# A change to a kernel

A Trainium2 kernel in raw Bass. Each change is traced through the code before it is run; then its result is given, and at the end why.

## The inputs

From the reference program:

~~~python
kernel_name = 'mk_adaln_d2_jaxref_r8_ace0a3'
~~~

The reference program's inputs, by name, type and shape:

~~~text
L0_attn_x: float32 [1, 1024, 512]
L0_attn_A_log: float32 [512, 16]
L0_attn_D: float32 [512]
L0_attn_x_proj_w: float32 [48, 512]
L0_attn_dt_proj_w: float32 [512, 16]
L0_attn_dt_proj_b: float32 [512]
L0_ffn_base_W: float32 [512, 512]
L0_ffn_base_b: float32 [512]
L0_ffn_router_W: float32 [15, 512]
L0_ffn_router_b: float32 [15]
L0_ffn_A: float32 [8, 16, 512]
L0_ffn_B: float32 [8, 512, 16]
L0_ffn_expert_map: int32 [15]
L0_c: float32 [1, 512]
L0_wmod: float32 [512, 3072]
L1_attn_w_attn: float32 [512, 1536]
L1_attn_b_attn: float32 [1536]
L1_attn_w_proj: float32 [512, 512]
L1_attn_b_proj: float32 [512]
L1_ffn_w_gate: float32 [1376, 512]
L1_ffn_w_up: float32 [1376, 512]
L1_ffn_w_down: float32 [512, 1376]
L1_c: float32 [1, 512]
L1_wmod: float32 [512, 3072]
~~~

## The kernel

This version passes the check below. Parts that the changes do not touch are left out, as marked.

~~~python
import math
from contextlib import ExitStack
import numpy as np
import concourse.bass as bass
from concourse import mybir
SQRT_HALF = 0.5 ** 0.5
P = 128
T, D = 1024, 512
NT, DC = T // P, D // P
HALF = 512
NS, RANK = 16, 16
E, R, NR = 8, 16, 15
NH, HD = 32, 16
GH = 4
NG = NH // GH
INTER = 1376
IC = (INTER + P - 1) // P
EPS = 1e-5
QK_ORDER = (0, 4, 1, 5, 2, 6, 3, 7)
QK_FIRST = 2
V_FIRST = 1
LEAD = 12
MAGIC = 12582912.0
LOW = -3e38
ATT_K = 96
ATT_R = 3
ATT_A = 24
ATT_S = ATT_K + ATT_A
ATT_ALL = ATT_S + ATT_R
PARTS_Q = (0, 0, 1, 1, 0, 2)
PARTS_K = (0, 1, 0, 1, 2, 0)
# ... lines 32 to 35 left out
ALU = mybir.AluOpType
ACT = mybir.ActivationFunctionType
AX = mybir.AxisListType.X
UNITS = (
# ... lines 40 to 49 left out
NU = len(UNITS)
FU = NU * GH
U_A = 3
SUNITS = tuple(u for i in range(NT) for u in
               [(None, i, kb) for kb in range(i // 4 * 4, i + 1)] + [(j, i, 0) for j in range(GH) if i >= 4])
SU = len(SUNITS)
assert SU == FU
S_ALL = NG * SU
S_PRO = SU + LEAD
T_AT = 4
S_RING, S_POS, T_POS = [], [], []
for n_ in range(S_ALL + 1):
    if (n_ % SU == T_AT and n_ > SU) or n_ == S_ALL:
        T_POS.append(len(S_RING))
        S_RING.append(("T", len(T_POS) - 1))
# ... lines 65 to 67 left out
C_BANK, B_BANK, DA_BANK = 4, 5, 6
def program(nc, a, out):
    ctx = ExitStack()
    with ctx:
        KB = 1024
        base = 16512
        def at(name, kb, shape, dt=F32, off=0):
            return nc.alloc_sbuf_tensor_at(name, shape, dt, offset=base + int(kb * KB) + off)
        x_tok = at("x_tok", 0, [P, NT, D])
        xn = at("xn", 16, [P, 2, D])
# ... lines 78 to 81 left out
        def tiny(name, shape, dt=F32):
            n = int(np.prod(shape[1:])) * (2 if dt == BF16 else 4)
            t = nc.alloc_sbuf_tensor_at(name, shape, dt, offset=base + small[0])
            small[0] += (n + 31) // 32 * 32
            assert small[0] <= 30 * KB
            return t
# ... lines 88 to 97 left out
        mv = tiny("mv", [P, NT, 2])
        veps = tiny("veps", [P, NT])
        rstd = tiny("rstd", [P, NT])
        mhalf = tiny("mhalf", [P, NT])
        nA = tiny("nA", [P, DC * NS])
        dtb = tiny("dtb", [P, DC])
        Dp = tiny("Dp", [P, DC])
        bqk = tiny("bqk", [P, 8])
        state = tiny("state", [P, DC * NS])
        wrk = at("wrk", 30, [P, 512])
        F_AT, H_AT, WP_AT, G_AT = 32, 80, 96, 104
        wmod = at("wmod", F_AT, [P, DC, 6 * D])
        wg = at("wg", F_AT, [P, DC, INTER])
        wu = at("wu", F_AT, [P, DC, INTER], off=DC * INTER * 4)
        OT = at("OT", F_AT + 43, [P, T])
        hT = at("hT", H_AT, [P, DC, T])
        AO = at("AO", H_AT, [P, NT, D])
        wproj = at("wproj", WP_AT, [P, DC, D])
        wbase = at("wbase", G_AT, [P, DC, D])
        war = at("war", G_AT + 8, [P, DC, E * R + NR])
        wlb = at("wlb", G_AT + 8, [P, D], off=2304)
        xpw = at("xpw", G_AT + 8, [P, DC, 64], off=2304 + 2048)
        dtw = at("dtw", G_AT + 8, [RANK, D], off=2304 + 2048 + 1024)
        wattn = at("wattn", G_AT + 16, [P, DC, 3 * D])
        dtT = at("dtT", G_AT + 40, [P, DC, T])
        uT = at("uT", G_AT + 56, [P, DC, T])
        RG = G_AT + 72
        sp_log = at("sp_log", RG, [P, DC, HALF])
        sp_exp = at("sp_exp", RG + 8, [P, DC, HALF])
        sp_w = at("sp_w", RG + 16, [P, DC, HALF])
        dBx = at("dBx", RG + 8, [P, DC, HALF])
        hs = at("hs", RG, [P, DC, HALF])
        hC = at("hC", RG + 16, [P, DC, HALF])
        C_sb = at("C_sb", RG + 24, [P, 2, HALF])
        dtin = at("dtin", RG + 24, [RANK, T])
        BCs = at("BCs", WP_AT + 4, [96, T], BF16)
        zb = at("zb", WP_AT + 6, [P, HALF], BF16)
        mid = at("mid", 16, [2 * NS, T], BF16)
        bcf = at("bcf", WP_AT, [2 * NS, T])
        lgt = at("lgt", RG, [P, NT, NR])
        prb = at("prb", RG + 1, [P, NT, NR])
        cmpg = at("cmpg", RG + 2, [P, NT, NR, NR])
        cmpe = at("cmpe", RG + 10, [P, NT, NR, NR])
        rank = at("rank", RG + 18, [P, NT, NR])
        wexp = at("wexp", RG + 19, [P, NT, E])
        lower = at("lower", RG + 20, [P, NR, NR])
        onehot = at("onehot", RG + 21, [P, E, NR])
        eidx = at("eidx", RG + 22, [P, E, NR])
        emapi = at("emapi", RG + 23, [P, NR], I32)
        emapf = at("emapf", RG + 23, [P, NR], F32, off=64)
        rb = at("rb", RG + 23, [P, NR], F32, off=128)
        rsum8 = at("rsum8", RG + 23, [P, 4, NT], F32, off=256)
        hw = at("hw", G_AT + 40, [P, NT, P])
        hwT = at("hwT", G_AT + 44, [P, T])
        yst = at("yst", G_AT + 48, [P, 2, D])
        bbc = at("bbc", G_AT + 52, [P, D])
        qkf = at("qkf", G_AT + 40, [P, 2, HALF])
        qkp = at("qkp", G_AT + 44, [P, 3, 3, HALF], BF16)
        vbc = at("vbc", 16, [P, D])
        V = at("V", G_AT + 70, [P, NT, NH, 32])
        prob = at("prob", G_AT, [P, 4, GH, HALF])
        stack = [at("stack0", G_AT + 54, [P, 2, GH, T], BF16), at("stack1", F_AT + 22, [P, 2, GH, T], BF16),
                 at("stack2", G_AT + 32, [P, 2, GH, T], BF16)]
        negm = at("negm", G_AT + 102, [P, P], BF16)
        mrow = at("mrow", 30, [P, NT, GH, NT])
        rr = at("rr", 31, [P, GH * NT])
        rd = at("rd", 31, [GH * NT, P], off=128)
        r3 = at("r3", G_AT + 53, [GH * NT, 3, P], BF16)
        rec = at("rec", 31, [P, 2, 4, GH], off=640)
        AOT = at("AOT", G_AT, [P, DC, T])
        bpc = at("bpc", 18, [P, D])
        f_e = at("f_e", G_AT, [P, 2, HALF])
        f_r = at("f_r", G_AT + 4, [P, 2, HALF])
        f_y = at("f_y", G_AT + 8, [P, 2, HALF])
        f_s = at("f_s", G_AT + 12, [P, 2, HALF])
        f_a = at("f_a", G_AT + 16, [P, 2, HALF])
        f_m = at("f_m", G_AT + 20, [P, 2, HALF])
        wd = at("wd", G_AT + 24, [P, IC, D])
        inter = at("inter", G_AT + 46, [P, IC, T], BF16)
        wdp = at("wdp", G_AT + 68, [P, 3, IC, D], BF16)
        ps = ctx.enter_context(nc.psum_tensor("ps", [P, 8, HALF], F32))
        parts_dram = nc.dram_tensor("parts_dram", (3, 2 * D, T), BF16, kind="Internal").ap()
        sems = {}
        def sem(name):
            if name not in sems:
                sems[name] = ctx.enter_context(nc.semaphore(name))
            return sems[name]
        for n in ("in_c in_x in_id in_misc in_l0 in_lf in_attn in_proj in_gate in_up in_down wd_p0 wd_p1 wd_p2 wd_r0 wd_r1 in_att "
                  "c_exp c_silu mod_acc mod_prod mod_mm mod_done mod_rest negA setup "
                  "ln_ve ln_rstd ln_norm ln_tr ln_hT "
                  "xp_mm xp_dt xp_bc dt_mm sp_e sp_w sp_act sp_lo sp_dve sp_free "
                  "b_mm c_mm c_evac da_done dbx_done scan_done st_done hc_done sum_done y_done ym yt "
                  "x0 ar_mm r_soft r_exp hw_done hw_tr hw_evac f0_mm f0_y x1 x1pre bias0 "
                  "qk_mm qk_evac qk_split v_mm v_done "
                  "s_mm m_done r_part rec_done r_rdy rt_mm rt_evac st_mm exp_done pv_done ot_evac ot_tr ao_done v_ones "
                  "aot_tr aot_evac pj_mm pj_y x2 x2pre bias1 "
                  "g_mm f_exp f_sgn f_y0 f_out dn_mm dn_y0 dn_sgn dn_y dn_done out_dma dchain pchain achain").split():
            sem(n)
        in_wm = [[sem(f"in_wm{l}{k}") for k in range(DC)] for l in range(2)]
        qk_wr = [sem(f"qk_wr{i}") for i in range(3)]
        stk = [sem(f"stk{i}") for i in range(3)]
        rrow = [sem(f"rrow{i}") for i in range(3)]
        S = sems
        block = ctx.enter_context(nc.Block())
        def half(h):
            return slice(h * HALF, (h + 1) * HALF)
        def tile(t):
            return slice(t * P, (t + 1) * P)
        def s_steps(t, k):
            return max(0, S_PRO * ((t - V_FIRST) * DC + k + 1) // ((NT - V_FIRST) * DC))
        def scan_turns(eng, body):
            for h in range(2):
                body(h, 0, h == 0, False)
                with eng.Fori(1, NS // 2 - 1) as m:
                    body(h, m, False, False)
                body(h, NS // 2 - 1, False, True)
        def M_of(i):
            return min(P, INTER - (i % IC) * P)
        @block.sync
        def _(sp):
            def load(dst, src, s):
                sp.dma_start(dst, src).then_inc(s, 16)
            load(cc[:], a["c"], S["in_c"])
# ... lines 221 to 246 left out
            def load_rows(s):
                for j in range(GH):
                    load(stack[s][ATT_K:ATT_S, 0, j, :].bitcast(U16), a["qconst"], S["in_att"])
                    load(stack[s][ATT_S:ATT_ALL, 1, j, :].bitcast(U16), a["kones"], S["in_att"])
# ... lines 251 to 255 left out
            def load_stack(g):
                for a_ in range(2):
                    pair = slice(2 * a_, 2 * a_ + 2)
                    for o, order in ((0, PARTS_Q), (1, PARTS_K)):
                        for b, part in enumerate(order):
                            at_ = o * D + (g * GH + a_ * 2) * HD
                            load(stack[g % 3][16 * b:16 * b + 16, o, pair, :],
                                 parts_dram[part, at_:at_ + 2 * HD, :].rearrange("(h d) t -> d h t", d=HD), stk[g % 3])
                    load(stack[g % 3][ATT_K:ATT_S, 1, pair, :].bitcast(U16),
                         a["alibi"][g * GH + 2 * a_:g * GH + 2 * a_ + 2, :, :].rearrange("h r t -> r h t"), stk[g % 3])
            for i in range(16):
# ... lines 267 to 273 left out
                for part in range(3):
                    sp.dma_start(parts_dram[part, ob * P:(ob + 1) * P, half(h)], qkp[:, i % 3, part, :]) \
                      .then_inc(qk_wr[i % 3], 16)
            for i in range(3):
                sp.wait_ge(qk_wr[i], 16 * 3 * len(range(i, 16, 3)))
            def load_shift(g):
                sp.wait_ge(S["rt_evac"], g + 1)
                for r in range(3):
                    load(stack[g % 3][ATT_S + r:ATT_S + r + 1, 0, :, :]
                         .rearrange("o h (i c) -> o (h i) c", c=P), r3[:, r, :], rrow[g % 3])
# ... lines 284 to 303 left out
        def _(pool):
            n = [0]
            def link(ins):
                n[0] += 1
                ins.then_inc(S["pchain"], 1)
                pool.wait_ge(S["pchain"], n[0])
            pool.memset(ones[:], 1.0).then_inc(S["setup"], 1)
            pool.memset(zb[:], 0.0).then_inc(S["setup"], 1)
            pool.memset(state[:], 0.0).then_inc(S["setup"], 1)
            link(pool.memset(mhalf[:], -0.5))
            def ln_rstd(l, h):
                pool.wait_ge(S["ln_ve"], 2 * l + h + 1)
                pool.tensor_tensor(rstd[:, 4 * h:4 * h + 4], veps[:, 4 * h:4 * h + 4], mhalf[:, 0:4], ALU.pow) \
                    .then_inc(S["ln_rstd"], 1)
            def pre_add(l, s, row):
                for t in range(NT):
                    pool.wait_ge(S["ln_norm"], NT * l + t + 1)
                    pool.tensor_tensor(x_tok[:, t, :], x_tok[:, t, :], row, ALU.add).then_inc(S[s], 1)
            ln_rstd(0, 0)
            ln_rstd(0, 1)
            for i in range(2 * DC):
                h, c = i // DC, i % DC
                if c == 0:
                    for c_ in range(DC):
                        pool.wait_ge(S["sp_e"], DC * h + c_ + 1)
                        pool.tensor_tensor(uT[:, c_, half(h)], sp_exp[:, c_, :], uT[:, c_, half(h)], ALU.subtract) \
                            .then_inc(S["sp_lo"], 1)
                pool.wait_ge(S["sp_dve"], i + 1)
                link(pool.tensor_tensor(dtT[:, c, half(h)], dtT[:, c, half(h)], sp_log[:, c, :], ALU.add))
                pool.tensor_tensor(uT[:, c, half(h)], dtT[:, c, half(h)], hT[:, c, half(h)], ALU.mult) \
                    .then_inc(S["sp_free"], 1)
            pool.wait_ge(S["sp_free"], 2 * DC)
            def scan(h, m, first_, last):
                for o in range(2):
                    N = m * 2 + (16 * h + o)
                    pool.wait_ge(S["c_evac"], N + 1)
                    for c in range(DC):
                        pool.wait_ge(S["scan_done"], N * DC + (c + 1))
                        if not (first_ and o == 0):
                            pool.wait_ge(S["sum_done"], N * DC + (c - 3))
                        pool.tensor_tensor(hC[:, c, :], hs[:, c, :], C_sb[:, o, :], ALU.mult) \
                            .then_inc(S["hc_done"], 1)
            scan_turns(pool, scan)
            ln_rstd(1, 0)
            ln_rstd(1, 1)
            pool.wait_ge(S["bias0"], 16 * 5 + 1)
            pre_add(1, "x1pre", bbc[:])
            pool.wait_ge(S["mod_prod"], 2)
            link(pool.tensor_tensor(wmod[:, 0, :], wmod[:, 0, :], wmod[:, 1, :], ALU.add))
            pool.wait_ge(S["mod_prod"], DC)
            link(pool.tensor_tensor(wmod[:, 2, :], wmod[:, 2, :], wmod[:, 3, :], ALU.add))
            pool.tensor_tensor(wmod[:, 0, :], wmod[:, 0, :], wmod[:, 2, :], ALU.add).then_inc(S["mod_acc"], 1)
            ln_rstd(2, 0)
            ln_rstd(2, 1)
            pool.wait_ge(S["x1"], NT)
            pool.memset(V[:, :, :, HD:32], 1.0).then_inc(S["v_ones"], 1)
            pool.wait_ge(S["bias1"], 16 * 2 + 1)
            pre_add(2, "x2pre", bpc[:])
            ln_rstd(3, 0)
            ln_rstd(3, 1)
            for i in range(IC + 1):
                for part, k in ((0, i), (1, i - 1)):
                    if 0 <= k < IC:
                        M = M_of(k)
                        pool.wait_ge(S[f"wd_p{part}"], k + 1)
                        pool.tensor_tensor(wd[0:M, k, :], wd[0:M, k, :], wdp[0:M, part, k, :], ALU.subtract) \
                            .then_inc(S[f"wd_r{part}"], 1)
        @block.scalar
        def _(act):
            n = [0]
            def link(ins):
                n[0] += 1
                ins.then_inc(S["achain"], 1)
                act.wait_ge(S["achain"], n[0])
            A_ = act.activation
            act.preload_act_table_set("natural_log_exp_and_others")
            act.wait_ge(S["in_c"], 16)
            A_(ce[:], cc[:], ACT.Exp, scale=-1.0).then_inc(S["c_exp"], 1)
            def ln_out(l, layer, jshift, jscale, halves=(0, 1)):
                for h in halves:
                    act.wait_ge(S["ln_tr"], NT * l + 4 * h + 4)
                    if h == 0:
                        act.wait_ge(S["mod_done"], layer + 1)
                    for c in range(DC):
                        A_(hT[:, c, half(h)], ps[:, 4 * h + c, :], ACT.Identity,
                           scale=modc[:, layer, jscale, c:c + 1], bias=modc[:, layer, jshift, c:c + 1]) \
                            .then_inc(S["ln_hT"], 1)
            act.wait_ge(S["in_misc"], 16 * 6)
            A_(nA[:], nA[:], ACT.Exp).then_inc(S["negA"], 1)
            ln_out(0, 0, 0, 1)
            for h in range(2):
                for c in range(DC):
                    i = DC * h + c
                    act.wait_ge(S["dt_mm"], i + 1)
                    if h:
                        act.wait_ge(S["sp_free"], c + 1)
                    link(A_(sp_log[:, c, :], ps[:, 4 * h + c, :], ACT.Abs, bias=dtb[:, c:c + 1]))
                    link(A_(sp_exp[:, c, :], sp_log[:, c, :], ACT.Exp, scale=-1.0))
                    A_(uT[:, c, half(h)], sp_exp[:, c, :], ACT.Square, scale=SQRT_HALF).then_inc(S["sp_e"], 1)
                for c in range(DC):
                    act.wait_ge(S["sp_w"], DC * h + c + 1)
                    A_(sp_log[:, c, :], sp_w[:, c, :], ACT.Ln).then_inc(S["sp_act"], 1)
            act.wait_ge(S["sp_free"], 2 * DC)
            act.wait_ge(S["negA"], 2)
            def scan(h, m, first_, last):
                for o in range(2):
                    N = m * 2 + (16 * h + o)
                    act.wait_ge(S["c_mm"], N + 1)
                    if not first_:
                        act.wait_ge(S["hc_done"], N * DC - 4)
                    A_(C_sb[:, o, :], ps[:, C_BANK, :], ACT.Copy).then_inc(S["c_evac"], 1)
                    for c in range(DC):
                        if not (first_ and o == 0 and c < 2):
                            act.wait_ge(S["scan_done"], N * DC + (c - 1))
                        A_(ps[:, DA_BANK + c % 2, :], dtT[:, c, half(h)], ACT.Exp,
                           scale=nA[:, bass.ds(m * 2 + (o + c * NS), 1)]).then_inc(S["da_done"], 1)
            scan_turns(act, scan)
            ln_out(1, 0, 3, 4)
            for k in range(DC):
                act.wait_ge(in_wm[1][k], 16)
                A_(wmod[:, k, :], wmod[:, k, :], ACT.Identity, scale=sc[:, 1, k:k + 1]).then_inc(S["mod_prod"], 1)
            act.wait_ge(S["r_soft"], 1)
            A_(prb[:], lgt[:], ACT.Exp).then_inc(S["r_exp"], 1)
            for b in range(2):
                act.wait_ge(S["hw_tr"], 4 * b + 4)
                A_(hwT[:, half(b)], ps[:, b, :], ACT.Copy).then_inc(S["hw_evac"], 1)
            ln_out(2, 1, 0, 1, (0,))
            for i in range(16):
                if i == QK_FIRST:
                    ln_out(2, 1, 0, 1, (1,))
                act.wait_ge(S["qk_mm"], i + 1)
                if i >= 2:
                    act.wait_ge(S["qk_split"], i - 1)
                ob = QK_ORDER[i % 8]
                A_(qkf[:, i % 2, :], ps[:, i % 4, :], ACT.Identity, bias=bqk[:, ob:ob + 1],
                   scale=1.0 / HD if ob < DC else 1.0).then_inc(S["qk_evac"], 1)
            def evacuate(g, b):
                act.wait_ge(S["pv_done"], g * NU + (U_A + 1 if b == 0 else NU))
                if g:
                    act.wait_ge(S["ot_tr"], 2 * (g - 1) + b + 1)
                A_(OT[:, half(b)], ps[:, 6 + b, :], ACT.Copy).then_inc(S["ot_evac"], 1)
            for F in range(NG * FU):
                g, f = F // FU, F % FU
                u, j = F // GH, F % GH
                act.wait_ge(S["st_mm"], F + 1)
                if j == 0 and u >= 4:
                    act.wait_ge(S["pv_done"], u - 3)
                A_(prob[:, u % 4, j, :], ps[:, 3 + F % 3, :], ACT.Exp).then_inc(S["exp_done"], 1)
                if g and f == 4:
                    evacuate(g - 1, 1)
                if f == 20:
                    evacuate(g, 0)
            evacuate(NG - 1, 1)
            for h in range(2):
                act.wait_ge(S["aot_tr"], 4 * h + 4)
                for c in range(DC):
                    A_(AOT[:, c, half(h)], ps[:, 4 * h + c, :], ACT.Copy).then_inc(S["aot_evac"], 1)
            ln_out(3, 1, 3, 4, (0,))
            for i in range(2 * IC):
# ... lines 463 to 465 left out
                M = min(P, INTER - ib * P)
                for part in range(3):
                    k = i - part
                    if 0 <= k < IC:
                        if part == 0 and k == 0:
                            act.wait_ge(S["in_down"], 32)
                        if part:
                            act.wait_ge(S[f"wd_r{part - 1}"], k + 1)
                        A_(wdp[0:M_of(k), part, k, :], wd[0:M_of(k), k, :], ACT.Copy).then_inc(S[f"wd_p{part}"], 1)
                act.wait_ge(S["g_mm"], i + 1)
                if i >= 2:
                    act.wait_ge(S["f_y0"], i - 1)
                link(A_(f_e[0:M, s, :], ps[0:M, 2 * s, :], ACT.Exp, scale=-1.0))
                link(A_(f_e[0:M, s, :], f_e[0:M, s, :], ACT.Ln, bias=1.0))
                A_(f_e[0:M, s, :], f_e[0:M, s, :], ACT.Exp, scale=-1.0).then_inc(S["f_exp"], 1)
                act.wait_ge(S["f_y0"], i + 1)
                if i >= 2:
                    act.wait_ge(S["f_out"], i - 1)
                A_(f_s[0:M, s, :], f_y[0:M, s, :], ACT.Sign).then_inc(S["f_sgn"], 1)
            for t in range(NT):
                act.wait_ge(S["dn_y0"], t + 1)
                if t >= 2:
                    act.wait_ge(S["dn_y"], t - 1)
                A_(f_s[:, t % 2, :], f_y[:, t % 2, :], ACT.Sign).then_inc(S["dn_sgn"], 1)
        @block.tensor
        def _(pe):
            mm = pe.matmul
            def ln_transpose(l, h):
                for t in range(4 * h, 4 * h + 4):
                    pe.wait_ge(S["ln_norm"], NT * l + t + 1)
                    for c in range(DC):
                        ins = pe.transpose(ps[:, 4 * h + c, (t % 4) * P:(t % 4 + 1) * P],
                                           xn[:, t % 2, c * P:(c + 1) * P], identf[:])
                    ins.then_inc(S["ln_tr"], 1)
            def modulations(layer, cols, rows, bank):
                pe.wait_ge(S["mod_acc"], layer + 1)
                for j in cols:
                    for c in range(DC):
                        ins = mm(ps[:, bank, j * DC + c:j * DC + c + 1], wmod[:, 0, j * D + c * P:j * D + (c + 1) * P],
                           ones[:, 0:1], start=True, stop=True)
                for r, j in enumerate(rows):
                    ins = mm(ps[:, bank + 1 + r, :], ones[:], wmod[:, 0, j * D:(j + 1) * D], start=True, stop=True)
                ins.then_inc(S["mod_mm"], 1)
            pe.wait_ge(S["in_id"], 16)
            pe.wait_ge(S["setup"], 3)
            ln_transpose(0, 0)
            modulations(0, (0, 1), (), 6)
            pe.wait_ge(S["mod_done"], 1)
            ln_transpose(0, 1)
            pe.wait_ge(S["in_l0"], 32)
            for h in range(2):
                pe.wait_ge(S["ln_hT"], 4 * h + 4)
                for k in range(DC):
                    ins = mm(ps[0:64, 4 * h, :], xpw[:, k, :], hT[:, k, half(h)], start=(k == 0), stop=(k == DC - 1))
                ins.then_inc(S["xp_mm"], 1)
                pe.wait_ge(S["xp_dt"], h + 1)
                for c in range(DC):
                    mm(ps[:, 4 * h + c, :], dtw[:, c * P:(c + 1) * P], dtin[:, half(h)], start=True, stop=True) \
                        .then_inc(S["dt_mm"], 1)
            pe.wait_ge(S["sp_dve"], 2)
            pe.wait_ge(S["sp_e"], 2)
            modulations(0, (2, 3, 4), (5,), 0)
            def broadcast(h, n, guarded):
                if guarded:
                    pe.wait_ge(S["dbx_done"], n * DC + 16 * h * DC)
                mm(ps[:, B_BANK, :], sel[:, bass.ds(n, 1)].to_broadcast([96, P]), BCs[:, half(h)],
                   start=True, stop=True).then_inc(S["b_mm"], 1)
                if guarded:
                    pe.wait_ge(S["c_evac"], n + 16 * h)
                mm(ps[:, C_BANK, :], sel[:, bass.ds(n + NS, 1)].to_broadcast([96, P]), BCs[:, half(h)],
                   start=True, stop=True).then_inc(S["c_mm"], 1)
            def scan(h, m, first_, last):
                if isinstance(m, int) and m == 0:
                    if h == 0:
                        pe.wait_ge(S["in_misc"], 16 * 6)
                        pe.wait_ge(S["xp_bc"], 2)
                        pe.wait_ge(S["sp_dve"], 2 * DC)
                        pe.wait_ge(S["sp_act"], 2 * DC)
                        pe.wait_ge(S["mod_rest"], 1)
                    else:
                        pe.wait_ge(S["x0"], 4)
                    for c in range(DC):
                        mm(ps[:, c, :], zb[:, 0:P], zb[:], start=True, stop=False, skip_group_check=True)
                    broadcast(h, 0, h > 0)
                for o in range(2):
                    N = m * 2 + (16 * h + o)
                    for c in range(DC):
                        if c == 1 and not (last and o == 1):
                            broadcast(h, m * 2 + (1 + o), True)
                        pe.wait_ge(S["hc_done"], N * DC + (c + 1))
                        mm(ps[:, c, :], identf[:], hC[:, c, :], start=False, stop=False,
                           skip_group_check=True).then_inc(S["sum_done"], 1)
                if last:
                    for c in range(DC):
                        ins = mm(ps[:, c, :], zb[:, 0:P], zb[:], start=False, stop=True, skip_group_check=True)
                    ins.then_inc(S["y_done"], 1)
                    pe.wait_ge(S["ym"], 4 * h + 4)
                    for t in range(4):
                        for c in range(DC):
                            ins = pe.transpose(ps[:, t, c * P:(c + 1) * P],
                                               dtT[:, c, (4 * h + t) * P:(4 * h + t + 1) * P], identf[:])
                        ins.then_inc(S["yt"], 1)
            scan_turns(pe, scan)
            pe.wait_ge(S["x0"], NT)
# ... lines 570 to 578 left out
            def base_out(t):
                for k in range(DC):
                    mm(ps[:, 4 + t % 4, :], hT[:, k, tile(t)], wbase[:, k, :], start=(k == 0), stop=False)
            def lora_out(t):
                mm(ps[:, 4 + t % 4, :], hwT[:, tile(t)], wlb[:], start=False, stop=True).then_inc(S["f0_mm"], 1)
            for t in range(4):
                base_out(t)
# ... lines 586 to 600 left out
            for i in range(16):
# ... lines 602 to 608 left out
                for k in range(DC):
                    ins = mm(ps[:, i % 4, :], wattn[:, k, ob * P:(ob + 1) * P], hT[:, k, half(h)],
                             start=(k == 0), stop=(k == DC - 1))
                ins.then_inc(S["qk_mm"], 1)
            def ring_free(pos):
                if pos >= 3:
                    what, k = S_RING[pos - 3]
                    if what == "S":
                        pe.wait_ge(S["m_done"], k + 1)
                    else:
                        pe.wait_ge(S["rt_evac"], k + 1)
            def shift_transpose(g):
                ring_free(T_POS[g])
                pe.wait_ge(S["r_rdy"], g + 1)
                pe.transpose(ps[0:GH * NT, T_POS[g] % 3, 0:P], rr[:], identf[:]).then_inc(S["rt_mm"], 1)
            def scores(n):
                g, (j, i, kb) = n // SU, SUNITS[n % SU]
                if n % SU == T_AT and g:
                    shift_transpose(g - 1)
                if n % SU == 0:
# ... lines 629 to 634 left out
                if j is None:
                    for j_ in range(GH):
                        ins = mm(ps[:, bank, tile(j_)], qk[0:ATT_S, 0, j_, tile(i)], qk[0:ATT_S, 1, j_, tile(kb)],
                                 start=True, stop=kb < i)
                        if kb == i:
                            ins = mm(ps[:, bank, tile(j_)], negm[:], identb[:], start=False, stop=True)
                else:
                    ins = mm(ps[:, bank, :], qk[0:ATT_S, 0, j, tile(i)], qk[0:ATT_S, 1, j, 0:HALF], start=True, stop=True)
                ins.then_inc(S["s_mm"], 1)
            def transposed_scores(F):
# ... lines 645 to 651 left out
                for kb, q0, w, col in UNITS[u]:
                    diag = q0 == kb * P
                    ins = mm(ps[:, bank, col:col + w], qk[0:ATT_ALL, 1, j, tile(kb)], qk[0:ATT_ALL, 0, j, q0:q0 + w],
                             start=True, stop=not diag)
                    if diag:
                        ins = mm(ps[:, bank, col:col + P], identb[:], negm[:], start=False, stop=True)
                ins.then_inc(S["st_mm"], 1)
            def weighted_values(U, piece):
                g, u = U // NU, U % NU
                if piece == 0:
                    if u == 0 and g:
                        pe.wait_ge(S["ao_done"], 2 * g - 1)
                    if u == 2 and g:
                        pe.wait_ge(S["ao_done"], 2 * g)
                    pe.wait_ge(S["exp_done"], GH * (U + 1))
                kb, q0, w, col = UNITS[u][piece]
                b = q0 // HALF
                for j in range(GH):
                    ins = mm(ps[32 * j:32 * j + 32, 6 + b, q0 % HALF:q0 % HALF + w],
                             V[:, kb, g * GH + j, :], prob[:, U % 4, j, col:col + w],
                             start=(kb == 0), stop=(u == NU - 1 or (u == U_A and b == 0)), skip_group_check=True)
                if piece == len(UNITS[u]) - 1:
                    ins.then_inc(S["pv_done"], 1)
            def back(g, b):
                pe.wait_ge(S["ot_evac"], 2 * g + b + 1)
                for t in range(4):
                    ins = pe.transpose(ps[:, 6 + b, tile(t)], OT[:, (4 * b + t) * P:(4 * b + t + 1) * P], identf[:])
                ins.then_inc(S["ot_tr"], 1)
# ... lines 680 to 695 left out
            for F in range(NG * FU):
# ... lines 697 to 702 left out
                transposed_scores(F)
                if U >= 0 and 0 <= j - 2 < len(UNITS[U % NU]):
                    weighted_values(U, j - 2)
                if g and f == 8:
                    back(g - 1, 1)
                if f == 24:
# ... lines 709 to 720 left out
            for t in range(NT):
                pe.wait_ge(S["aot_evac"], 4 if t < 4 else 8)
                for k in range(DC):
                    ins = mm(ps[:, t, :], AOT[:, k, tile(t)], wproj[:, k, :], start=(k == 0), stop=(k == DC - 1))
# ... lines 725 to 729 left out
            for i in range(2 * IC):
# ... lines 731 to 734 left out
                M = M_of(i)
# ... lines 736 to 738 left out
                for b, w in ((0, wg), (1, wu)):
                    for k in range(DC):
                        ins = mm(ps[0:M, 2 * s + b, :], w[:, k, ib * P:ib * P + M], hT[:, k, half(h)],
                                 start=(k == 0), stop=(k == DC - 1))
                ins.then_inc(S["g_mm"], 1)
            pe.wait_ge(S["wd_p2"], IC)
            for t in range(NT):
# ... lines 746 to 748 left out
                for k in range(IC):
                    M = M_of(k)
                    for part in range(3):
                        ins = mm(ps[:, 4 + t % 4, :], inter[0:M, k, tile(t)], wdp[0:M, part, k, :],
                                 start=(k == 0 and part == 0), stop=(k == IC - 1 and part == 2))
                ins.then_inc(S["dn_mm"], 1)
        @block.vector
        def _(v):
            n = [0]
            def link(ins):
                n[0] += 1
                ins.then_inc(S["dchain"], 1)
                v.wait_ge(S["dchain"], n[0])
            ts, tt, stt = v.tensor_scalar, v.tensor_tensor, v.scalar_tensor_tensor
            def ln_stats(tiles):
                for t in tiles:
                    v.bn_stats(stats[:, t, :], x_tok[:, t, :]).then_inc(S["dchain"], 1)
                    n[0] += 1
            def ln_var(h):
                v.wait_ge(S["dchain"], n[0])
                for t in range(4 * h, 4 * h + 4):
                    v.bn_aggr(mv[:, t, :], stats[:, t, :]).then_inc(S["dchain"], 1)
                    n[0] += 1
                v.wait_ge(S["dchain"], n[0])
                ts(veps[:, 4 * h:4 * h + 4], mv[:, 4 * h:4 * h + 4, 1], EPS, None, ALU.add).then_inc(S["ln_ve"], 1)
            def ln_norm(l, h):
                v.wait_ge(S["ln_rstd"], 2 * l + h + 1)
                for t in range(4 * h, 4 * h + 4):
                    if not (l == 0 and t < 2):
                        v.wait_ge(S["ln_tr"], NT * l + t - 1)
                    ts(xn[:, t % 2, :], x_tok[:, t, :], mv[:, t, 0:1], rstd[:, t:t + 1], ALU.subtract, ALU.mult) \
                        .then_inc(S["ln_norm"], 1)
            def mod_sum(layer):
                v.wait_ge(in_wm[layer][0], 16)
                link(ts(wmod[:, 0, :], wmod[:, 0, :], sc[:, layer, 0:1], None, ALU.mult))
                for k in range(1, DC):
                    v.wait_ge(in_wm[layer][k], 16)
                    ins = stt(wmod[:, 0, :], wmod[:, k, :], sc[:, layer, k:k + 1], wmod[:, 0, :], ALU.mult, ALU.add)
                    if k < DC - 1:
                        link(ins)
                ins.then_inc(S["mod_acc"], 1)
            def gate(dst, src, tmp):
                link(ts(tmp, src, 0.0, 2.0, ALU.is_ge, ALU.mult))
                link(stt(dst, tmp, 1.0, src, ALU.subtract, ALU.mult))
                link(ts(dst, dst, 0.25, None, ALU.max))
                link(stt(dst, tmp, 1.0, dst, ALU.subtract, ALU.mult))
# ... lines 795 to 810 left out
            for h in range(2):
                v.wait_ge(S["xp_mm"], h + 1)
                link(v.tensor_copy(dtin[:, half(h)], ps[0:RANK, 4 * h, :]))
                v.tensor_copy(bcf[:, half(h)], ps[32:64, 4 * h, :]).then_inc(S["xp_dt"], 1)
            v.wait_ge(S["negA"], 1)
            v.wait_ge(S["in_misc"], 16 * 6)
            link(ts(bqk[:, 0:4], bqk[:, 0:4], 1.0 / HD, None, ALU.mult))
            ts(nA[:], nA[:], -1.0, None, ALU.mult).then_inc(S["negA"], 1)
            def split_bc(h):
                b, m_ = bcf[:, half(h)], mid[:, half(h)]
                v.wait_ge(S["xp_dt"], h + 1)
                link(v.tensor_copy(BCs[0:32, half(h)], b))
                link(tt(b, b, BCs[0:32, half(h)], ALU.subtract))
                link(v.tensor_copy(m_, b))
                link(v.tensor_copy(BCs[32:64, half(h)], m_))
                link(tt(b, b, m_, ALU.subtract))
                v.tensor_copy(BCs[64:96, half(h)], b).then_inc(S["xp_bc"], 1)
            for h in range(2):
                for c in range(DC):
                    v.wait_ge(S["sp_e"], DC * h + c + 1)
                    ts(sp_w[:, c, :], sp_exp[:, c, :], 1.0, None, ALU.add).then_inc(S["sp_w"], 1)
                split_bc(h)
                for c in range(DC):
                    ts(dtT[:, c, half(h)], ps[:, 4 * h + c, :], dtb[:, c:c + 1], 0.0, ALU.add, ALU.max)
                    v.wait_ge(S["sp_act"], DC * h + c + 1)
                    link(stt(sp_w[:, c, :], sp_w[:, c, :], 1.0, sp_exp[:, c, :], ALU.subtract, ALU.subtract))
                    link(tt(sp_log[:, c, :], sp_log[:, c, :], sp_w[:, c, :], ALU.subtract))
                    v.wait_ge(S["sp_lo"], DC * h + c + 1)
                    link(tt(sp_log[:, c, :], sp_log[:, c, :], uT[:, c, half(h)], ALU.max))
                    tt(sp_log[:, c, :], sp_log[:, c, :], sp_exp[:, c, :], ALU.min).then_inc(S["sp_dve"], 1)
            v.wait_ge(S["mod_mm"], 2)
            link(v.tensor_copy(modc[:, 0, 2:5, :], ps[:, 0, 8:20].rearrange("p (j c) -> p j c", c=DC)))
            gate(gb0[:], ps[:, 1, :], wrk[:])
            link(v.tensor_copy(modt[:, 0, :], modc[:, 0, 2, :]))
            gate(modc[:, 0, 2, :], modt[:, 0, :], modt[:, 1, :])
            ts(modc[:, 0, 4, :], modc[:, 0, 4, :], 1.0, None, ALU.add).then_inc(S["mod_rest"], 1)
            v.wait_ge(S["sp_free"], 2 * DC)
            v.wait_ge(S["setup"], 3)
            def scan(h, m, first_, last):
                def driven(o, c):
                    N = m * 2 + (16 * h + o)
                    v.wait_ge(S["b_mm"], N + 1)
                    if not (first_ and o == 0):
                        v.wait_ge(S["scan_done"], N * DC + (c - 3))
                    tt(dBx[:, c, :], uT[:, c, half(h)], ps[:, B_BANK, :], ALU.mult).then_inc(S["dbx_done"], 1)
                def keep_state(o, c):
                    v.wait_ge(S["scan_done"], m * 2 * DC + ((16 * h + o) * DC + c + 1))
                    v.tensor_copy(state[:, bass.ds(m * 2 + (o + c * NS), 1)], hs[:, c, HALF - 1:HALF]) \
                        .then_inc(S["st_done"], 1)
                if isinstance(m, int) and m == 0:
                    driven(0, 0)
                before = None
                for o in range(2):
                    N = m * 2 + (16 * h + o)
                    for c in range(DC):
                        if not (last and o == 1 and c == DC - 1):
                            driven(o + (c + 1) // DC, (c + 1) % DC)
                        v.wait_ge(S["da_done"], N * DC + (c + 1))
                        v.wait_ge(S["dbx_done"], N * DC + (c + 1))
                        if not (first_ and o == 0):
                            v.wait_ge(S["hc_done"], N * DC + (c - 3))
                        init = 0.0 if h == 0 else state[:, bass.ds(m * 2 + (o + c * NS), 1)]
                        v.tensor_tensor_scan(hs[:, c, :], ps[:, DA_BANK + c % 2, :], dBx[:, c, :], init,
                                             ALU.mult, ALU.add).then_inc(S["scan_done"], 1)
                        if before and h == 0:
                            keep_state(*before)
                        before = (o, c)
                if h == 0:
                    keep_state(*before)
                if last:
                    v.wait_ge(S["y_done"], h + 1)
                    for c in range(DC):
                        link(stt(dtT[:, c, half(h)], hT[:, c, half(h)], Dp[:, c:c + 1], ps[:, c, :], ALU.mult, ALU.add))
                        ts(dtT[:, c, half(h)], dtT[:, c, half(h)], modc[:, 0, 2, c:c + 1], None, ALU.mult) \
                            .then_inc(S["ym"], 1)
                    for t in range(4):
                        v.wait_ge(S["yt"], 4 * h + t + 1)
                        tt(x_tok[:, 4 * h + t, :], x_tok[:, 4 * h + t, :], ps[:, t, :], ALU.add).then_inc(S["x0"], 1)
                    for t in range(4 * h, 4 * h + 4):
                        v.wait_ge(S["x0"], t + 1)
                        ln_stats((t,))
                    ln_var(h)
                    if h == 0:
                        v.wait_ge(S["st_done"], DC * NS)
            scan_turns(v, scan)
            v.wait_ge(S["x0"], NT)
            ln_norm(1, 0)
            ln_norm(1, 1)
            v.wait_ge(S["bias0"], 16 * 5)
            tt(bbc[:], bbc[:], gb0[:], ALU.mult).then_inc(S["bias0"], 1)
            link(v.tensor_copy(emapf[:], emapi[:]))
            link(tt(onehot[:], eidx[:], emapf[:].unsqueeze(1).to_broadcast([P, E, NR]), ALU.is_equal))
            for b in range(4):
                v.wait_ge(S["ar_mm"], 2 * b + 2)
# ... lines 905 to 943 left out
            def gated(mmsem, ysem, xsem, presem, bank, g, halfway=None):
                for t in range(NT + 2):
                    if t == NT // 2 and halfway:
                        halfway()
                    if t < NT:
# ... lines 949 to 962 left out
            def layer1_mods():
                v.wait_ge(S["mod_mm"], 3)
                pm = ps[:, 1, 0:24].rearrange("p (j c) -> p j c", c=DC)
                link(v.tensor_copy(modc[:, 1, 0:2, :], pm[:, 0:2, :]))
                link(v.tensor_copy(modc[:, 1, 3:5, :], pm[:, 3:5, :]))
                gate(ga1[:], ps[:, 2, :], wrk[:])
                gate(gb1[:], ps[:, 3, :], wrk[:])
                link(ts(modc[:, 1, 1, :], modc[:, 1, 1, :], 1.0, None, ALU.add))
                link(ts(modc[:, 1, 4, :], modc[:, 1, 4, :], 1.0, 1.0 / 128.0, ALU.add, ALU.mult))
                ts(modc[:, 1, 3, :], modc[:, 1, 3, :], 1.0 / 128.0, None, ALU.mult).then_inc(S["mod_done"], 1)
# ... lines 973 to 987 left out
            def value(t):
                v.wait_ge(S["v_mm"], t + 1)
                tt(V[:, t, :, 0:HD], ps[:, 4 + t % 4, :].rearrange("p (h d) -> p h d", d=HD),
                   vbc[:].rearrange("p (h d) -> p h d", d=HD), ALU.add).then_inc(S["v_done"], 1)
            def maximum(n):
                j, i, kb = SUNITS[n % SU]
                bank = S_POS[n] % 3
                if n % SU == 0 and n:
                    v.wait_ge(S["r_rdy"], n // SU)
                v.wait_ge(S["s_mm"], n + 1)
                if j is None:
                    v.reduce_max(mrow[:, kb, :, i], ps[:, bank, :].rearrange("p (j c) -> p j c", c=P), AX) \
                        .then_inc(S["m_done"], 1)
                else:
                    v.reduce_max(mrow[:, 0, j, i:i + 1], ps[:, bank, :], AX).then_inc(S["m_done"], 1)
                g = n // SU
                if n % SU == SU - 1:
                    v.wait_ge(S["m_done"], n + 1)
                    if g:
                        v.wait_ge(S["rt_mm"], g)
                    v.tensor_reduce(rr[:], mrow[:].rearrange("p k j i -> p (j i) k"), AX, ALU.max, negate=True) \
                        .then_inc(S["r_rdy"], 1)
                if g and n % SU == T_AT - 1:
                    split_shift(g - 1)
            def split_shift(g):
                v.wait_ge(S["rt_mm"], g + 1)
                if g:
                    v.wait_ge(rrow[(g - 1) % 3], 16 * 3 * ((g - 1) // 3 + 1))
                pr = ps[0:GH * NT, T_POS[g] % 3, 0:P]
                v.tensor_copy(r3[:, 0, :], pr).then_inc(S["r_part"], 1)
                v.wait_ge(S["r_part"], g * 3 + 1)
                tt(rd[:], pr, r3[:, 0, :], ALU.subtract).then_inc(S["r_part"], 1)
                v.wait_ge(S["r_part"], g * 3 + 2)
                v.tensor_copy(r3[:, 1, :], rd[:]).then_inc(S["r_part"], 1)
                v.wait_ge(S["r_part"], g * 3 + 3)
                tt(r3[:, 2, :], rd[:], r3[:, 1, :], ALU.subtract).then_inc(S["rt_evac"], 1)
            def normalise(g, b):
                v.wait_ge(S["ot_tr"], g * 2 + (b + 1))
                o = ps[:, 6 + b, :].rearrange("p (t j d) -> p t j d", t=4, d=32)
                v.reciprocal(rec[:, b, :, :], o[:, :, :, HD]).then_inc(S["rec_done"], 1)
                v.wait_ge(S["rec_done"], g * 2 + (b + 1))
                tt(AO[:, 4 * b:4 * b + 4, g * (GH * HD):(g + 1) * (GH * HD)].rearrange("p t (j d) -> p t j d", d=HD),
                   o[:, :, :, 0:HD], rec[:, b, :, :].unsqueeze(3).to_broadcast([P, 4, GH, HD]), ALU.mult) \
                    .then_inc(S["ao_done"], 1)
# ... lines 1032 to 1044 left out
            for F in range(NG * FU):
# ... lines 1046 to 1048 left out
                if F + S_PRO == S_ALL + T_AT:
                    split_shift(NG - 1)
                if g and f == 11:
                    normalise(g - 1, 1)
                if f == 27:
# ... lines 1054 to 1058 left out
            def trunc(y, s, M, sgn_sem, sgn_count, dst):
                link(ts(f_a[0:M, s, :].bitcast(I32), y.bitcast(I32), 0x7FFFFFFF, None, ALU.bitwise_and))
                link(ts(f_m[0:M, s, :], f_a[0:M, s, :], MAGIC, None, ALU.add))
                link(stt(f_a[0:M, s, :], f_m[0:M, s, :], MAGIC, f_a[0:M, s, :], ALU.subtract, ALU.subtract))
                link(stt(f_m[0:M, s, :], f_a[0:M, s, :], 0.0, f_m[0:M, s, :], ALU.is_gt, ALU.subtract))
                v.wait_ge(sgn_sem, sgn_count)
                return stt(dst, f_m[0:M, s, :], MAGIC, f_s[0:M, s, :], ALU.add, ALU.mult)
            for i in range(2 * IC):
                h, ib, s = i // IC, i % IC, i % 2
                M = M_of(i)
# ... lines 1069 to 1074 left out
                v.wait_ge(S["f_y0"], i + 1)
                trunc(f_y[0:M, s, :], s, M, S["f_sgn"], i + 1, inter[0:M, ib, half(h)]).then_inc(S["f_out"], 1)
            for t in range(NT):
                s = t % 2
# ... lines 1079 to 1086 left out
def bf16_bits(x):
    b = np.ascontiguousarray(x, dtype=np.float32).view(np.uint32)
    return ((b + 0x7FFF + ((b >> 16) & 1)) >> 16).astype(np.uint16)
def bf16_value(b):
    return (b.astype(np.uint32) << 16).view(np.float32)
def alibi_slopes():
    cp2 = 2 ** math.floor(math.log2(NH))
    b = 2 ** (-2 ** (-(math.log2(cp2) - 3)))
    return (b ** np.arange(1, cp2 + 1, dtype=np.float32)).astype(np.float32)
def constants():
    def three(x):
        h = bf16_bits(x)
        m = bf16_bits(x - bf16_value(h))
        return h, m, bf16_bits(x - bf16_value(h) - bf16_value(m))
# ... lines 1101 to 1109 left out
    return {
        "ident": np.eye(P, dtype=np.float32), "identb": bf16_bits(np.eye(P)),
        "sel": bf16_bits(np.tile(np.eye(2 * NS), (3, 1))),
        "negm": bf16_bits(np.where(p[:, None] > p[None, :], -1e38, 0.0)),
        "qconst": bf16_bits(qconst), "kones": bf16_bits(np.ones((ATT_R, T))), "alibi": alibi,
        "lower": np.tile(np.tril(np.ones((NR, NR), np.float32), -1)[None], (P, 1, 1)),
        "eidx": np.tile(np.arange(E, dtype=np.float32)[None, :, None], (P, 1, NR)),
    }
def kernel(**inp):
# ... lines 1119 to 1128 left out
    arrays = dict(
# ... lines 1130 to 1133 left out
        D=cols(g["L0_attn_D"]), dt_b=cols(g["L0_attn_dt_proj_b"]),
# ... lines 1135 to 1145 left out
    aps = {k: nc.dram_tensor(f"in_{k}", x.shape, mybir.dt.from_np(x.dtype), kind="ExternalInput").ap()
           for k, x in arrays.items()}
    out = nc.dram_tensor("out_x", (T, D), F32, kind="ExternalOutput").ap()
# ... lines 1149 to 1152 left out
~~~

## The check

Each version is built for the chip and then run in the instruction-level simulator with its race detector on. The run must end, and the outputs must be finite and agree with the reference within bounds. A version can fail by a data race, a semaphore race, a deadlock, NaN or inf, wrong values, a read of memory that it has not written, or a refusal by the build. The simulator fills memory that was never written with NaN and refuses most reads of bytes that still belong to an earlier tile.

## Change 1, to the kernel above

~~~diff
--- before.py
+++ after.py
@@ -126,6 +126,8 @@
         sp_exp = at("sp_exp", RG + 8, [P, DC, HALF])
         sp_w = at("sp_w", RG + 16, [P, DC, HALF])
         dBx = at("dBx", RG + 8, [P, DC, HALF])
+        dB3 = [dBx[:, DC - 1, :], at("dB3", RG + 28, [P, HALF])[:]]
+        B_sb = at("B_sb", 30, [P, HALF])
         hs = at("hs", RG, [P, DC, HALF])
         hC = at("hC", RG + 16, [P, DC, HALF])
         C_sb = at("C_sb", RG + 24, [P, 2, HALF])
@@ -186,7 +188,7 @@
                   "c_exp c_silu mod_acc mod_prod mod_mm mod_done mod_rest negA setup "
                   "ln_ve ln_rstd ln_norm ln_tr ln_hT "
                   "xp_mm xp_dt xp_bc dt_mm sp_e sp_w sp_act sp_lo sp_dve sp_free "
-                  "b_mm c_mm c_evac da_done dbx_done scan_done st_done hc_done sum_done y_done ym yt "
+                  "b_mm c_mm c_evac b_evac da_done dbx_done dbx3_done scan_done st_done hc_done sum_done y_done ym yt "
                   "x0 ar_mm r_soft r_exp hw_done hw_tr hw_evac f0_mm f0_y x1 x1pre bias0 "
                   "qk_mm qk_evac qk_split v_mm v_done "
                   "s_mm m_done r_part rec_done r_rdy rt_mm rt_evac st_mm exp_done pv_done ot_evac ot_tr ao_done v_ones "
@@ -333,7 +335,14 @@
                 pool.tensor_tensor(uT[:, c, half(h)], dtT[:, c, half(h)], hT[:, c, half(h)], ALU.mult) \
                     .then_inc(S["sp_free"], 1)
             pool.wait_ge(S["sp_free"], 2 * DC)
+            def driven(h, N, o):
+                pool.wait_ge(S["b_evac"], N + 1)
+                pool.tensor_tensor(dB3[o], uT[:, DC - 1, half(h)], B_sb[:], ALU.mult).then_inc(S["dbx3_done"], 1)
             def scan(h, m, first_, last):
+                if isinstance(m, int) and m == 0:
+                    if h:
+                        pool.wait_ge(S["scan_done"], 16 * DC)
+                    driven(h, 16 * h, 0)
                 for o in range(2):
                     N = m * 2 + (16 * h + o)
                     pool.wait_ge(S["c_evac"], N + 1)
@@ -343,6 +352,8 @@
                             pool.wait_ge(S["sum_done"], N * DC + (c - 3))
                         pool.tensor_tensor(hC[:, c, :], hs[:, c, :], C_sb[:, o, :], ALU.mult) \
                             .then_inc(S["hc_done"], 1)
+                        if c == 1 and not (last and o == 1):
+                            driven(h, N + 1, 1 - o)
             scan_turns(pool, scan)
             ln_rstd(1, 0)
             ln_rstd(1, 1)
@@ -405,7 +416,14 @@
                     A_(sp_log[:, c, :], sp_w[:, c, :], ACT.Ln).then_inc(S["sp_act"], 1)
             act.wait_ge(S["sp_free"], 2 * DC)
             act.wait_ge(S["negA"], 2)
+            def copy_b(N, read):
+                act.wait_ge(S["b_mm"], N + 1)
+                if read:
+                    act.wait_ge(S["dbx3_done"], N)
+                A_(B_sb[:], ps[:, B_BANK, :], ACT.Copy).then_inc(S["b_evac"], 1)
             def scan(h, m, first_, last):
+                if isinstance(m, int) and m == 0:
+                    copy_b(16 * h, h > 0)
                 for o in range(2):
                     N = m * 2 + (16 * h + o)
                     act.wait_ge(S["c_mm"], N + 1)
@@ -417,6 +435,8 @@
                             act.wait_ge(S["scan_done"], N * DC + (c - 1))
                         A_(ps[:, DA_BANK + c % 2, :], dtT[:, c, half(h)], ACT.Exp,
                            scale=nA[:, bass.ds(m * 2 + (o + c * NS), 1)]).then_inc(S["da_done"], 1)
+                        if c == 2 and not (last and o == 1):
+                            copy_b(N + 1, True)
             scan_turns(act, scan)
             ln_out(1, 0, 3, 4)
             for k in range(DC):
@@ -527,7 +547,8 @@
             modulations(0, (2, 3, 4), (5,), 0)
             def broadcast(h, n, guarded):
                 if guarded:
-                    pe.wait_ge(S["dbx_done"], n * DC + 16 * h * DC)
+                    pe.wait_ge(S["dbx_done"], n * (DC - 1) + 16 * h * (DC - 1))
+                    pe.wait_ge(S["b_evac"], n + 16 * h)
                 mm(ps[:, B_BANK, :], sel[:, bass.ds(n, 1)].to_broadcast([96, P]), BCs[:, half(h)],
                    start=True, stop=True).then_inc(S["b_mm"], 1)
                 if guarded:
@@ -849,7 +870,7 @@
             def scan(h, m, first_, last):
                 def driven(o, c):
                     N = m * 2 + (16 * h + o)
-                    v.wait_ge(S["b_mm"], N + 1)
+                    v.wait_ge(S["b_evac"], N + 1)
                     if not (first_ and o == 0):
                         v.wait_ge(S["scan_done"], N * DC + (c - 3))
                     tt(dBx[:, c, :], uT[:, c, half(h)], ps[:, B_BANK, :], ALU.mult).then_inc(S["dbx_done"], 1)
@@ -863,14 +884,20 @@
                 for o in range(2):
                     N = m * 2 + (16 * h + o)
                     for c in range(DC):
-                        if not (last and o == 1 and c == DC - 1):
-                            driven(o + (c + 1) // DC, (c + 1) % DC)
+                        if c < DC - 2:
+                            driven(o, c + 1)
+                        elif c == DC - 1 and not (last and o == 1):
+                            driven(o + 1, 0)
                         v.wait_ge(S["da_done"], N * DC + (c + 1))
-                        v.wait_ge(S["dbx_done"], N * DC + (c + 1))
+                        if c < DC - 1:
+                            v.wait_ge(S["dbx_done"], N * (DC - 1) + (c + 1))
+                        else:
+                            v.wait_ge(S["dbx3_done"], N + 1)
                         if not (first_ and o == 0):
                             v.wait_ge(S["hc_done"], N * DC + (c - 3))
                         init = 0.0 if h == 0 else state[:, bass.ds(m * 2 + (o + c * NS), 1)]
-                        v.tensor_tensor_scan(hs[:, c, :], ps[:, DA_BANK + c % 2, :], dBx[:, c, :], init,
+                        v.tensor_tensor_scan(hs[:, c, :], ps[:, DA_BANK + c % 2, :],
+                                             dBx[:, c, :] if c < DC - 1 else dB3[o], init,
                                              ALU.mult, ALU.add).then_inc(S["scan_done"], 1)
                         if before and h == 0:
                             keep_state(*before)
~~~

### Trace

1. The hunks, in order.
- Adds `dB3` (slot 0 is `dBx[:, 3, :]`, slot 1 is new at `RG + 28`) and `B_sb` at 30 KB, both [P, 512] fp32.
- Adds semaphores `b_evac` and `dbx3_done`.
- Pool: new `driven` writes `dB3[o]` from `uT[:, 3]` and `B_sb`; called at m == 0 and after c == 1.
- ACT: new `copy_b` copies bank 5 to `B_sb`; called at m == 0 and after c == 2.
- PE: `broadcast` waits `dbx_done` at 3 per step and `b_evac`.
- DVE: `driven` waits `b_evac`, covers c = 0..2 only; the scan of c = 3 reads `dB3[o]` after `dbx3_done`.

2. Space. RG = 104 + 72 = 176. Slot 1 spans 204 to 206 KB and ends at byte 16512 + 210944 = 227456, below 229376. `C_sb` spans RG+24 to RG+28, so it ends where slot 1 begins. `negm` starts at G_AT+102 = 206 KB, just past it. `V` covers 174 to 206 KB, but its memset follows the pool scan and the `x1` wait. `dtin` covers 200 to 204 KB. No live overlap exists here. Two semaphores are added, under the 256 on the core, of which some are reserved.

3. Legality. Pool reads `uT` and `B_sb` and writes `dB3`, all SBUF, all starting at partition 0. The Trainium skill, "PSUM — Partial Sum Buffer", states that GpSimd cannot touch PSUM, and the pool operands keep clear of it. ACT reads PSUM and writes fp32 SBUF, which is legal. The wait values `N + 1` and `n + 16 * h` have the register form already used. `o` is a Python integer, so `dB3[o]` indexes at build time.

4. `B_sb` has the bytes of `wrk`. Can `copy_b(0, False)` overtake `gate(gb0[:], ps[:, 1, :], wrk[:])`? The copy waits `b_mm >= 1`. PE issues that matmul after `pe.wait_ge(S["mod_rest"], 1)`. The last reader of `wrk` in `gate` is a `link`, waited on before the `mod_rest` instruction issues. That chain orders it. Later writers of these bytes are the gates in `layer1_mods` and `mrow`. They follow the DVE scan, whose last c = 3 step waited `dbx3_done >= 32`, covering all 32 pool reads.

5. Counts. Each half has 16 steps N. ACT copies once at m == 0 and 15 more times, so `b_evac` reaches 16, then 32, and `b_evac >= N + 1` means copy N is complete. Pool matches, with `dbx3_done` at 16 and 32. DVE `driven` runs (N,1) at c = 0, (N,2) at c = 1 and (N+1,0) at c = 3, with (16h,0) up front: 3 per step. The scan (N,c) wait of 3N + c + 1 is exactly driven (N,c): N = 0 gives 1, 2, 3; N = 31 gives 94, 95, 96.

6. Bank 5. For step N' = n + 16h, PE waits `dbx_done >= 3N'` and `b_evac >= N'`. At N' = 1 these are 3 and 1, meaning all DVE reads and the copy of step 0. At N' = 16 they are 48 and 16, both reached in half 0. Can ACT and DVE read bank 5 together? The same page warns that two readers of one bank collide. DVE reads of step N wait `b_evac >= N + 1`, so they follow copy N. Copy N+1 waits `b_mm >= N + 2`, whose matmul waited `dbx_done >= 3(N+1)`. The three engines take the bank in turn.

7. `B_sb` reuse. Copy N waits `dbx3_done >= N`, the completed pool read of step N-1; at N = 16 `read` is `h > 0` and the value is 16. The pool read waits `b_evac >= N + 1`. Both directions are covered. `uT` was written by pool itself, and `pool.wait_ge(S["sp_free"], 2 * DC)` precedes the scan.

8. `dB3` reuse. Step N uses slot N % 2. Pool writes slot 1-o for N+1 after c == 1 of step N, having waited `scan_done >= 4N + 2`. The last reader of that slot is scan (N-1,3), count 4N, which is covered. At N = 0 slot 1 had no reader. At h = 1, slot 0 was last read by scan (14,3), count 60, and pool waits for 64. The first write of slot 0 lands on `sp_exp[:, 3, :]`. Its last DVE reader increments `sp_dve` to 8, which pool waited on. Its ACT reader is covered by `sp_e` and its pool reader by the DVE wait on `sp_lo`. Write after write on a slot passes through `dbx3_done` and `scan_done`. Slot 1 is first written for N = 1 and read after `dbx3_done >= 2`.

9. Deadlock. ACT `copy_b(N+1)` sits between da(N,2) and da(N,3). It needs `b_mm >= N + 2`. PE issues that at c == 1 of step N, after `hc_done >= 4N + 1` and `dbx_done >= 3N + 3`. Driven (N,2) is issued before scan (N,1) and needs `b_evac >= N + 1` and `scan_done >= 4N - 1`, both earlier. hC(N,0) needs scan (N,0) and C copy N, both earlier on their queues. `dbx3_done >= N + 1` came during step N-1.

10. Pool now blocks on `b_evac >= N + 2` before hC(N,2). Does copy N+1 need hC(N,2)? It follows da(N,2), which waits `scan_done >= 4N + 1`, so it does not. On PE, the C matmul for N+1 waits `c_evac >= N + 1`, already met, and sum(N,1) waits hC(N,1), issued before the block. On DVE, driven (N+1,0) before scan (N,3) needs copy N+1, which depends on no later DVE work. Scan (N,3) then needs da(N,3), waiting `scan_done >= 4N + 2`, and `hc_done >= 4N`. No cycle forms.

11. Boundaries. At h = 0, ACT waits `b_mm >= 1`; PE needs `sp_act >= 8` and `mod_rest`, both issued before the scans. At h = 1, PE waits `x0 >= 4`, produced in the DVE tail of half 0 from `y_done` and `yt`. Those need `hc_done >= 64`, which pool issues before its wait for `scan_done >= 64`. ACT has issued all half-0 work before `copy_b(16)`. The skips at `last and o == 1` agree on all four engines.

12. Semaphores. `b_evac` has one producer, ACT, and `dbx3_done` has one, pool, with one increment per instruction. Successive increments are separated by waits: copy N+1 waits pool read N, which waits copy N.

13. Values. The fp32 copy holds the broadcast of step N, and pool multiplies the same `uT[:, 3, half(h)]`. The product for c = 3 is the one DVE formed before. The declaration of `modc`, the sync tail and parts of `gated` are left out, and nothing above rests on them.

14. Weighing. No race, cycle, unwritten read or illegal operand was found. The riskiest new access is the first write of `B_sb` over `wrk`, closed by `pe.wait_ge(S["mod_rest"], 1)` ahead of the first `b_mm`. Next is the pool write of `dB3[1 - o]`, closed by the `scan_done` wait at 4N + 2. The forecast is a pass.

Verdict before the run: it passes the check (chance of passing: 88 in 100).

### Result

The version passed the check. It also gave the right result on a Trainium2 chip.

## Why change 1 passed

A near version failed with a data race:

~~~text
PsumBankConflict: PSUM bank conflict (core 0): Activation READ(ps) and the earlier DVE READ(ps) both use PSUM bank 5, partitions 0-31, and nothing orders them: the earlier instruction is DVE instruction #114 and engine Activation is only synchronized with DVE instructions through #112.
Prior Instruction I-6876 : DVE TensorTensor wait:S[b_mm]>=1 out=[dt.float32@dBx_92_set+512:[[2048, 128], [1, 512]]] in=[dt.float32@uT_88_set+1024:[[4096, 128], [1, 512]], dt.float32@ps_set+2560:[[4096, 128], [1, 512]]] op=AluOpType.mult  update:S[dbx_done]++1
[cut]
~~~

From that version to this one:

~~~diff
--- before.py
+++ after.py
@@ -871,5 +871,5 @@
                 def driven(o, c):
                     N = m * 2 + (16 * h + o)
-                    v.wait_ge(S["b_mm"], N + 1)
+                    v.wait_ge(S["b_evac"], N + 1)
                     if not (first_ and o == 0):
                         v.wait_ge(S["scan_done"], N * DC + (c - 3))
~~~

The change gives bank 5 a second reader. `copy_b` on ACT reads `ps[:, B_BANK, :]`, which `driven` on DVE also reads; before the change DVE was its only reader in the scan, so waiting on `b_mm` sufficed. The Trainium skill, "PSUM — Partial Sum Buffer", gives the deciding rule: two engines on one bank and quadrant at once collide, reads against reads included. The message applies the same rule.

`v.wait_ge(S["b_evac"], N + 1)` puts every DVE read of step N after copy N. Copy N+1 waits `b_mm >= N + 2`, and that matmul waited `dbx_done >= 3(N+1)`, all DVE reads so far. PE, ACT and DVE take the bank in turn.

The near version waited on `b_mm` there, so the same increment released both readers. Its message shows I-6876 with `wait:S[b_mm]>=1`, writing `dBx` at +512 and reading `uT` at +1024 and `ps` at +2560. That is `driven(0, 1)` on bank 5 (5 × 512). The ACT instruction is not printed; it is likely `copy_b(16 * h, h > 0)` at h = 0, whose only wait is `b_mm >= 1`, since the next copy already follows `dbx_done >= 3`. The near version on the chip: not run.

The trace in hindsight. Step 6 decided it: it asked whether ACT and DVE could read bank 5 together and closed the question with `b_evac >= N + 1`, the line the near version lacked. Step 14 left that access out of its ranking and named the `B_sb` write over `wrk` as riskiest.

Step 9 is false at two values: "`dbx3_done >= N + 1` came during step N-1". At N = 0 and 16 that increment comes from `driven(h, 16 * h, 0)` ahead of step N. No cycle follows.

Steps 2 and 4 could not see left-out users of these bytes; step 4 also omitted `rr`, `rd` and `rec`, which share `B_sb`. The pass shows no race there in the simulator.

To carry over. When a change adds an ACT or DVE reader of a PSUM bank and quadrant that the other engine already reads, check that the two readers are ordered against each other, in both directions where the bank is reused; a wait by each on the producing matmul does not order them.
